# A change to a kernel

A Trainium2 kernel in raw Bass. Each change is traced through the code before it is run; then its result is given, and at the end why.

## The inputs

The reference program's inputs, by name, type and shape:

~~~text
x: float32 [16, 56, 128]
ctx_1024: float32 [16, 1500, 128]
mask_BxSxS2_if1: int32 [16, 56, 1500]
g_xattn: float32 [1]
g_ffn: float32 [1]
L0_xattn_qw: float32 [128, 128]
L0_xattn_qb: float32 [128]
L0_xattn_kw: float32 [128, 128]
L0_xattn_kb: float32 [128]
L0_xattn_vw: float32 [128, 128]
L0_xattn_vb: float32 [128]
L0_xattn_ow: float32 [128, 128]
L0_xattn_ob: float32 [128]
L0_ffn_gate_w: float32 [128, 8]
L0_ffn_bias: float32 [8]
L0_ffn_up_w: float32 [8, 128, 512]
L0_ffn_up_b: float32 [8, 512]
L0_ffn_down_w: float32 [8, 512, 128]
L0_ffn_down_b: float32 [8, 128]
L0_ffn_sw_up: float32 [128, 512]
L0_ffn_sb_up: float32 [512]
L0_ffn_sw_down: float32 [512, 128]
L0_ffn_sb_down: float32 [128]
~~~

## The kernel

This version passes the check below. Parts that the changes do not touch are left out, as marked.

~~~python
from contextlib import ExitStack
import numpy as np
import concourse.bass as bass
from concourse import mybir
ALU = mybir.AluOpType
ACT = mybir.ActivationFunctionType
F32 = mybir.dt.float32
F16 = mybir.dt.float16
I32 = mybir.dt.int32
AX = mybir.AxisListType
P = 128
B, S, D, H = 16, 56, 128, 16
DH = D // H
NK = 1500
HK = NK // 2
KT = 12
KLAST = NK - (KT - 1) * P
PAIRS = H // 2
QW = 2 * S
HQ = H * S
TOK = B * S
TT = TOK // P
MROW = 64
ONEROW = 96
QSPLIT = ONEROW - MROW
NR = S + 1
ROWS = MROW + NR
NCH = 3
CH = 512
NB = 3
VW = DH + 1
CG = 4
CW = 32
HG = 3
WIDE = CG * HG
VPAD = VW * (H - 1) + CW
BIG = 32768.0
E = 8
NE = E + 1
HID = 4 * D
HC = HID // P
EPS = 1e-5
HALF = TOK // 2
W_SCALE = 64.0
TILES = [range(0, 4), range(4, TT)]
HR = 6
READY = (B - 2) * S // P
RSQRT_SEED = float(0x5f375a86)
NORM_OPS = 13
def constants():
    row = np.arange(P)
    group, lane = row // CW, row % CW
    own = (lane[:, None] // VW == np.arange(HG)).astype(np.float32)
    first = group * CW
    den = np.stack([np.where(lane < HG * VW, first + lane // VW * VW, first), first])
    spread = (row[:, None, None] == den[None]).astype(np.float32)
    skip = np.insert(np.eye(S, dtype=np.float32), QSPLIT, 0.0, axis=0)
    mask_row = np.zeros((P, S), np.float32)
# ... lines 59 to 64 left out
    rank = np.tile(np.arange(E, 0, -1, dtype=np.float32), (P, TT))
    return {
        "c_f32": np.concatenate([np.eye(P, dtype=np.float32), spread.reshape(P, 2 * P), own], axis=1),
        "c_rows": mask_row,
# ... lines 69 to 72 left out
def flamingo_kernel(nc, d, out):
    with ExitStack() as ctx:
        def sb(name, shape, dt=F32):
            return ctx.enter_context(nc.sbuf_tensor(name, shape, dt))
        def sem(name):
            return ctx.enter_context(nc.semaphore(name))
# ... lines 79 to 99 left out
        ctxT = sb("ctxT", [P, NB, NK])
        k_raw = sb("k_raw", [P, NK])
        zero = sb("zero", [P, 1])
        k_hi = sb("k_hi", [P, NK], F16)
        k_lo = sb("k_lo", [P, NK], F16)
        keys = sb("keys", [P, NB, PAIRS, NK], F16)
        qrs = sb("qrs", [P, NB, PAIRS, 2, S], F16)
        v_ext = sb("v_ext", [P, NB, KT, VPAD])
        own_pv = sb("own_pv", [P, HG, S])
        sums = sb("sums", [P, 2, S])
        max_part = sb("max_part", [QW, PAIRS, NCH])
        neg_max = sb("neg_max", [QW, PAIRS], F16)
        probs = sb("probs", [P, 4, HQ])
        recip = sb("recip", [P, 2, S])
        attn = sb("attn", [P, 2, TOK])
        ow_rows = sb("ow_rows", [P, 2, D])
        x_tok = sb("x_tok", [P, TT, D])
        o_bias = sb("o_bias", [1, D])
        gate_w = sb("gate_w", [P, E])
        gate_b = sb("gate_b", [P, E])
        up_bias = sb("up_bias", [P, NE * HC])
        up_w = sb("up_w", [P, 2, HID])
        down_w = sb("down_w", [P, 2, HC, D])
        ln_stat = sb("ln_stat", [P, TT, 6])
        ln_mv = sb("ln_mv", [P, TT, 2])
# ... lines 125 to 130 left out
        lnT = xnT = ctxT[:, NB - 1, 0:TOK]
        q_hi, q_lo = [probs[:, x, 0:TOK // 2].bitcast(F16) for x in range(2)]
        score = sb("score", [P, TT, E])
        topv = sb("topv", [P, 2, TT])
# ... lines 135 to 141 left out
        HELD = 5
# ... lines 143 to 146 left out
        bias_p, bias_lo = k_hi[0:2, 0:NE * D], k_lo[0:1, 0:NE * D]
        hid_raw = [probs[:, i, :] for i in range(3)]
        ring = ctx.enter_context(nc.psum_tensor("ring", [P, 3, 512], F32))
        st = ctx.enter_context(nc.psum_tensor("st", [P, 2, 2, 512], F32))
        pv = ctx.enter_context(nc.psum_tensor("pv", [P, 512], F32))
# ... lines 152 to 159 left out
        mask_abs_done any_row_done any_spread any_done mask_ready qrs_made
        k_made k_raw_stored k_hi_made k_lo_made v_made v_stored
        scored max_read max_merged max_turned max_copied
        st_made exps_done pv_done masked pv_read sums_done spread_made recip_done attn_stored
        ffn_consts bias_loaded bias_scaled bias_hi_done bias_lo_done bias_moved
        gates_tanh projected x1_done ffn_stats ffn_step ffn_ln_done xn_turned xn_copied
# ... lines 166 to 170 left out
        ctx_loaded = [sem(f"s_ctx_loaded{u}") for u in range(NB)]
        mask_placed = [sem(f"s_mask_placed{u}") for u in range(NB)]
        keys_placed = [sem(f"s_keys_placed{u}") for u in range(NB)]
        up_loaded = [sem(f"s_up_loaded{u}") for u in range(2)]
        down_loaded = [sem(f"s_down_loaded{u}") for u in range(2)]
        block = ctx.enter_context(nc.Block())
        def turn(k, u):
            return k - u + 2
        def buf(b, off):
            return (b[1] + off) % NB
        def lap(b, off):
            return b[2] + (b[1] + off) // NB
        def known(k, below):
            return isinstance(k, int) and k < below
        def has(k, off):
            return not isinstance(k, int) or 0 <= k + off < B
        def tile_keys(j):
            return P if j < KT - 1 else KLAST
        def chunk(c):
            return slice(c * CH, min((c + 1) * CH, NK))
        def width(c):
            return chunk(c).stop - c * CH
        S_ORDER = ((0, 0), (0, 1), (1, 0), (1, 1), (1, 4), (2, 0), (2, 1), (3, 1), (3, 4), (4, 1), (4, 2), (4, 3),
                   (5, 2), (5, 3), (5, 4), (6, 1), (6, 2), (6, 3), (7, 4), (8, 1), (8, 3), (9, 1), (9, 4), (10, 1))
        S_SLOTS = {place: (m,) for m, place in enumerate(S_ORDER)}
        S_STEPS = [[m for m, place in enumerate(S_ORDER) if place[0] == j] for j in range(KT)]
        SCORES = PAIRS * NCH
        K_STEPS, ANY_STEP, V_STEPS, ATTN_STEP, TURN_STEP = (0, 1, 2), 3, (4, 5, 6), 8, 11
        NORM_STEP, RECIP_STEP = 1, 8
        def sp_load_ctx(sp, k, u):
            sp.dma_start(ctxT[:, u, :], d["ctx"][bass.ds(k, 1), :, :].rearrange("b d k -> d (b k)"))\
                .then_inc(ctx_loaded[u], 16)
        def sp_load_mask(sp, k):
            sp.dma_start(mask_raw[:, :], d["mask"][bass.ds(k, 1), :, :].rearrange("b q k -> q (b k)"))\
                .then_inc(s["mask_loaded"], 16)
        def sp_unit(sp, b):
            k, u, t = b
            if has(k, 3) and not known(k, 0):
                sp.wait_ge(s["v_made"], NCH * (k + 1))
                sp_load_ctx(sp, k + 3, u)
            if has(k, 2):
                w = buf(b, 2)
                sp.wait_ge(s["mask_ready"], k + 3)
                sp.wait_ge(s["mask_abs_done"], k + 3)
                if has(k, 3) and not known(k, -1):
                    sp_load_mask(sp, k + 3)
                if not known(k, 1):
                    sp.wait_ge(s["st_made"], KT * k)
                for h in range(2):
                    for r0, r1 in ((0, QSPLIT), (QSPLIT + 1, NR)):
                        sp.dma_start(keys[MROW + r0:MROW + r1, w, :, h * HK:(h + 1) * HK],
                                     mask_add[MROW * h + r0:MROW * h + r1, :].unsqueeze(1)
                                     .to_broadcast([r1 - r0, PAIRS, HK])).then_inc(mask_placed[w], 16)
                sp.wait_ge(s["k_lo_made"], NCH * (k + 3))
                for r in range(4):
                    sp.dma_start(keys[r:MROW:4, w, :, :], (k_lo if r % 2 else k_hi)[:, :])\
                        .then_inc(keys_placed[w], 16)
        def pe_k(pe, b, c):
            k, u, t = b
            w = buf(b, 2)
            if c == 0:
                pe.wait_ge(ctx_loaded[w], 16 * (lap(b, 2) + 1))
                if has(k, -2):
                    pe.wait_ge(s["recip_done"], k - 1)
                elif not known(k, 0):
                    pe.wait_ge(s["v_stored"], NCH * (k + 1))
                elif not known(k, -1):
                    pe.wait_ge(s["any_done"], 1)
            elif not known(k, -1):
                pe.wait_ge(s["k_raw_stored"], NCH * (k + 1) + c)
            nc.tensor.matmul((first_k[c] if known(k, -1) else misc)[:, 0:width(c)], w_qkv[:, 1, :], ctxT[:, w, chunk(c)],
                             start=True, stop=True).then_inc(s["k_made"], 1)
        def pe_any(pe, b):
            k, u, t = b
            if not known(k, -1):
                pe.wait_ge(s["k_raw_stored"], NCH * (k + 2))
            pe.wait_ge(s["any_row_done"], k + 3)
            nc.tensor.matmul(misc[:, 0:S], ones_h[:, :], any_row[:, :], start=True, stop=True)\
                .then_inc(s["any_spread"], 1)
        def pe_attn(pe, b):
            k, u, t = b
            if has(k, 1):
                pe.wait_ge(s["v_stored"], NCH * (k + 2))
            else:
                pe.wait_ge(s["recip_done"], k - 1)
            pe.wait_ge(s["sums_done"], k)
            for r in range(2):
                mm = nc.tensor.matmul(misc[:, r * S:(r + 1) * S], spread[:, r, :], sums[:, r, :],
                                      start=True, stop=True)
            mm.then_inc(s["spread_made"], 1)
        def pe_v(pe, b, c, half):
            k, u, t = b
            if c == 0 and not half:
                if has(k, 2):
                    pe.wait_ge(s["any_done"], k + 3)
                else:
                    pe.wait_ge(s["recip_done"], k - 1)
            elif not half:
                pe.wait_ge(s["v_stored"], NCH * (k + 1) + c)
            for i in range(2 * half, 2 * half + 2):
                j = 4 * c + i
                m = tile_keys(j)
                mm = nc.tensor.matmul(misc[0:m, i * P:(i + 1) * P], ctxT[:, buf(b, 1), j * P:j * P + m],
                                      w_qkv[:, 2, :], start=True, stop=True)
            if half:
                mm.then_inc(s["v_made"], 1)
        def pe_score(pe, b, m):
            k, u, t = b
            w = buf(b, 1)
            c, p = divmod(m, PAIRS)
            if m == 0:
                pe.wait_ge(s["qrs_made"], k + 2)
                pe.wait_ge(mask_placed[w], 64 * (lap(b, 1) + 1))
                pe.wait_ge(keys_placed[w], 64 * (lap(b, 1) + 1))
            if m >= 2:
                pe.wait_ge(s["max_read"], SCORES * (k + 1) + m - 1)
            elif not known(k, 0):
                pe.wait_ge(s["max_copied"], k + 1)
            nc.tensor.matmul(ring[0:QW, m % 2, 0:width(c)], qrs[0:ROWS, w, p, :, :].rearrange("r h q -> r (h q)"),
                             keys[0:ROWS, w, p, chunk(c)], start=True, stop=True).then_inc(s["scored"], 1)
        def pe_max_row(pe, b):
            k, u, t = b
            pe.wait_ge(s["max_merged"], k + 2)
            for p in range(PAIRS):
                mm = nc.tensor.matmul(ring[ONEROW:ONEROW + 1, p // 4, QW * (p % 4):QW * (p % 4 + 1)],
                                      neg_max[:, p:p + 1], ident_h[:, :], start=True, stop=True)
            mm.then_inc(s["max_turned"], 1)
        def pe_scores_t(pe, b, j):
            k, u, t = b
            m = tile_keys(j)
            if j == 0:
                pe.wait_ge(s["max_copied"], k + 1)
            if j >= 2 or not known(k, 1):
                pe.wait_ge(s["exps_done"], KT * k + j - 1)
            for p in range(PAIRS):
                mm = nc.tensor.matmul(st[0:m, j % 2, p // 4, QW * (p % 4):QW * (p % 4 + 1)],
                                      keys[0:ROWS, u, p, j * P:j * P + m],
                                      qrs[0:ROWS, u, p, :, :].rearrange("r h q -> r (h q)"),
                                      start=True, stop=True)
            mm.then_inc(s["st_made"], 1)
        def pe_pv(pe, b, j):
            k, u, t = b
            m = tile_keys(j)
            pe.wait_ge(s["exps_done"], KT * k + j + 1)
            if j == 0:
                pe.wait_ge(s["v_stored"], NCH * (k + 1))
                if not known(k, 1):
                    pe.wait_ge(s["pv_read"], 2 * k)
            first = [(g, 0) for g in range(CG)] + [(g, 1) for g in range(CG)]
            for g, last in first if j == 0 else PV_ORDER:
                rows = slice(CW * g, CW * (g + 1))
                h, n = (WIDE + g, 1) if last else (HG * g, HG)
                mm = nc.tensor.matmul(pv[rows, last * HG * S:last * HG * S + n * S],
                                      v_ext[0:m, u, j, VW * h:VW * h + CW],
                                      probs[0:m, j % 4, S * h:S * (h + n)],
                                      start=(j == 0 and not last), stop=(j == KT - 1), skip_group_check=True)
            mm.then_inc(s["pv_done"], 1)
        PV_ORDER = ((0, 0), (1, 0), (2, 1), (3, 1), (2, 0), (3, 0), (0, 1), (1, 1))
        LAG = 2
        def pe_pv_pair(pe, b, j):
            k, u, t = b
            if j % 2 and j > LAG and has(k, 0):
                for i in (j - LAG - 1, j - LAG):
                    pe_pv(pe, b, i)
            if j == LAG - 1 and has(k, -1):
                for i in range(KT - LAG, KT):
                    pe_pv(pe, (k - 1, buf(b, -1), None), i)
        def pe_slot(pe, b, j, x):
            if has(b[0], 1):
                for m in S_SLOTS.get((j, x), ()):
                    pe_score(pe, b, m)
        def pe_ready_tiles(pe, k, j):
            if (k, j) == (B - 2, 10):
                pe.wait_ge(s["attn_stored"], B - 2)
                pe_project(pe, GROUPS[0], misc)
            if (k, j) == (B - 1, 0):
                pe.wait_ge(s["x1_done"], 1)
                pe_project(pe, GROUPS[1], misc[:, 0:P * len(GROUPS[1])])
            if (k, j) == (B - 1, 8):
                pe.wait_ge(s["max_copied"], B)
                pe_turn_xn(pe, GROUPS[0])
            if (k, j) == (B - 1, 9):
                pe_turn_xn(pe, GROUPS[1])
        def pe_unit(pe, b):
            k, u, t = b
            for j in range(KT):
                if j in K_STEPS:
                    if has(k, 2):
                        pe_k(pe, b, K_STEPS.index(j))
                    pe_slot(pe, b, j, 0)
                if has(k, 0):
                    pe_scores_t(pe, b, j)
                pe_slot(pe, b, j, 1)
                if k >= B - 2:
                    pe_ready_tiles(pe, k, j)
                if j == ANY_STEP and has(k, 2):
                    pe_any(pe, b)
                if j == ATTN_STEP and has(k, -1):
                    pe_attn(pe, b)
                if j in V_STEPS:
                    if has(k, 1):
                        pe_v(pe, b, V_STEPS.index(j), 0)
                    pe_slot(pe, b, j, 2)
                    if has(k, 1):
                        pe_v(pe, b, V_STEPS.index(j), 1)
                pe_slot(pe, b, j, 3)
                pe_pv_pair(pe, b, j)
                pe_slot(pe, b, j, 4)
                if j == TURN_STEP and has(k, 1):
                    pe_max_row(pe, b)
        def act_k(act, b, c):
            k, u, t = b
            act.wait_ge(s["k_made"], NCH * (k + 2) + c + 1)
            if not known(k, -1):
                act.wait_ge(s["k_lo_made"], NCH * (k + 1) + c + 1)
            nc.scalar.activation(k_raw[:, chunk(c)], misc[:, 0:width(c)], ACT.Identity,
                                 bias=k_bias).then_inc(s["k_raw_stored"], 1)
        def act_v(act, b, c):
            k, u, t = b
            act.wait_ge(s["v_made"], NCH * (k + 1) + c + 1)
            if not known(k, 2):
                act.wait_ge(s["pv_done"], KT * (k - 1))
            src = misc[:, :].rearrange("p (i h w) -> p i h w", i=4, w=DH)
            dst = v_ext[:, buf(b, 1), 4 * c:4 * c + 4, 0:H * VW].rearrange("p i (h w) -> p i h w", w=VW)
            full = 4 if c < NCH - 1 else 3
            op = nc.scalar.activation(dst[:, 0:full, :, 1:VW], src[:, 0:full, :, :], ACT.Copy)
            if c == NCH - 1:
                op = nc.scalar.activation(dst[0:KLAST, 3, :, 1:VW], src[0:KLAST, 3, :, :], ACT.Copy)
            op.then_inc(s["v_stored"], 1)
        def act_max_row(act, b):
            k, u, t = b
            act.wait_ge(s["max_turned"], k + 2)
            nc.scalar.activation(qrs[ONEROW:ONEROW + 1, buf(b, 1), :, :, :]
                                 .rearrange("r (x p) h q -> r x (p h q)", x=2),
                                 ring[ONEROW:ONEROW + 1, 0:2, 0:4 * QW], ACT.Copy).then_inc(s["max_copied"], 1)
        def act_exp(act, b, j):
            k, u, t = b
            m = tile_keys(j)
            act.wait_ge(s["st_made"], KT * k + j + 1)
            if j >= 4 or not known(k, 1):
                act.wait_ge(s["pv_done"], KT * k + j - 3)
            nc.scalar.activation(probs[0:m, j % 4, :].rearrange("p (h c) -> p h c", h=2),
                                 st[0:m, j % 2, :, 0:HQ // 2], ACT.Exp).then_inc(s["exps_done"], 1)
        def act_unit(act, b):
            k, u, t = b
            for j in range(KT):
                if j in K_STEPS and has(k, 2):
                    act_k(act, b, K_STEPS.index(j))
                if has(k, 0):
                    act_exp(act, b, j)
                if j in V_STEPS and has(k, 1):
                    act_v(act, b, V_STEPS.index(j))
                if j == TURN_STEP and has(k, 1):
                    act_max_row(act, b)
        def dve_mask(dve, b):
            k, u, t = b
            dve.wait_ge(s["mask_loaded"], 16 * (k + 3))
            if not known(k, -1):
                dve.wait_ge(mask_placed[buf(b, 1)], 64 * (lap(b, 1) + 1))
            nc.vector.tensor_scalar(mask_add[:, :], mask_raw[:, :], 0.0, -BIG,
                                    ALU.is_equal, ALU.mult).then_inc(s["mask_ready"], 1)
            nc.vector.tensor_reduce(mask_abs[:, :], mask_raw[:, :], AX.X, ALU.max, apply_absolute_value=True)\
                .then_inc(s["mask_abs_done"], 1)
            dve.wait_ge(s["mask_abs_done"], k + 3)
            if not known(k, -1):
                dve.wait_ge(s["any_spread"], k + 2)
            nc.vector.tensor_scalar(any_row[:, :], c_rows[:, :], mask_abs[:, 0:1], 0.0,
                                    ALU.mult, ALU.is_gt).then_inc(s["any_row_done"], 1)
        def dve_any(dve, b):
            k, u, t = b
            dve.wait_ge(s["any_spread"], k + 3)
            if not known(k, -1):
                dve.wait_ge(s["qrs_made"], k + 2)
            nc.vector.scalar_tensor_tensor(out=any_key[:, :, :], in0=misc[:, 0:S].unsqueeze(1).to_broadcast([P, 2, S]),
                                           scalar=1.0, in1=halves[:, :, :], op0=ALU.min,
                                           op1=ALU.mult).then_inc(s["any_done"], 1)
        def dve_max(dve, b, m):
            k, u, t = b
            c, p = divmod(m, PAIRS)
            dve.wait_ge(s["scored"], SCORES * (k + 1) + m + 1)
            nc.vector.tensor_reduce(max_part[:, p, c:c + 1], ring[0:QW, m % 2, 0:width(c)], AX.X,
                                    ALU.max).then_inc(s["max_read"], 1)
        def dve_merge_max(dve, b):
            k, u, t = b
            dve.wait_ge(s["max_read"], SCORES * (k + 2))
            if not known(k, 0):
                dve.wait_ge(s["max_turned"], k + 1)
            nc.vector.tensor_reduce(neg_max[:, :], max_part[:, :, :], AX.X, ALU.max,
                                    negate=True).then_inc(s["max_merged"], 1)
        def dve_norm(dve, b):
            k, u, t = b
            dve.wait_ge(s["pv_done"], KT * k)
            if not known(k, 2):
                dve.wait_ge(s["attn_stored"], k - 1)
            nc.vector.tensor_tensor(own_pv[:, :, :], pv_own, own.unsqueeze(2).to_broadcast([P, HG, S]),
                                    ALU.mult).then_inc(s["pv_read"], 1)
            nc.vector.tensor_copy(sums[:, 1, :], pv_last).then_inc(s["pv_read"], 1)
            dve.wait_ge(s["pv_read"], 2 * k)
            nc.vector.tensor_reduce(sums[:, 0, :], own_pv[:, :, :].rearrange("p i q -> p q i"), AX.X,
                                    ALU.add).then_inc(s["sums_done"], 1)
        def dve_recip(dve, b):
            k, u, t = b
            dve.wait_ge(s["spread_made"], k)
            nc.vector.reciprocal(recip[:, :, :].rearrange("p r q -> p (r q)"),
                                 misc[:, 0:2 * S]).then_inc(s["recip_done"], 1)
        def dve_ready_tiles(dve, j):
            if j == 0:
                dve_x1(dve, 1, misc[:, 0:P * len(GROUPS[1])])
                dve.wait_ge(s["x1_done"], 2)
                dve_x1_stats(dve, 4, READY)
            if j == 2:
                dve_x1_norm(dve, 0, READY, 0)
            if j == 9:
                dve_xn_split(dve, 0)
            if j == 10:
                dve_xn_split(dve, 1)
        def dve_unit(dve, b):
            k, u, t = b
            if known(k, 0):
                dve_mask(dve, b)
            for j in range(KT):
                if j == ANY_STEP and has(k, 1):
                    dve_max(dve, b, S_STEPS[j][0])
                if j == ANY_STEP and has(k, 2):
                    dve_any(dve, b)
                for m in S_STEPS[j][j == ANY_STEP:] if has(k, 1) else ():
                    dve_max(dve, b, m)
                if j == NORM_STEP and has(k, -1):
                    dve_norm(dve, b)
                if k == B - 1:
                    dve_ready_tiles(dve, j)
                if j == RECIP_STEP and has(k, -1):
                    dve_recip(dve, b)
                if j == TURN_STEP - 1 and has(k, 1):
                    dve_merge_max(dve, b)
            if has(k, 3):
                dve_mask(dve, (k + 1, buf(b, 1), lap(b, 1)))
            if k == B - 2:
                dve_x1(dve, 0, misc)
                dve.wait_ge(s["x1_done"], 1)
                dve_x1_stats(dve, 0, 4)
        def pool_keys(pool, b, c):
            k, u, t = b
            pool.wait_ge(s["k_raw_stored"], NCH * (k + 1) + c + 1)
            if c == 0 and not known(k, -1):
                pool.wait_ge(keys_placed[buf(b, 1)], 64 * (lap(b, 1) + 1))
            nc.gpsimd.tensor_tensor(k_hi[:, chunk(c)], k_raw[:, chunk(c)], zero[:, :].to_broadcast([P, width(c)]),
                                    ALU.add).then_inc(s["k_hi_made"], 1)
            pool.wait_ge(s["k_hi_made"], NCH * (k + 2) + c + 1)
            nc.gpsimd.tensor_tensor(k_lo[:, chunk(c)], k_raw[:, chunk(c)], k_hi[:, chunk(c)],
                                    ALU.subtract).then_inc(s["k_lo_made"], 1)
        def pool_queries(pool, b):
            k, u, t = b
            pool.wait_ge(s["any_done"], k + 3)
            if not known(k, 1):
                pool.wait_ge(s["st_made"], KT * k)
            nc.gpsimd.tensor_tensor(qrs[0:ROWS, buf(b, 2), :, :, :],
                                    queries[:, :, k + 2:k + 3, :].to_broadcast([ROWS, PAIRS, 2, S]),
                                    any_key[0:ROWS, :, :].unsqueeze(1).to_broadcast([ROWS, PAIRS, 2, S]),
                                    ALU.mult).then_inc(s["qrs_made"], 1)
        def pool_attn(pool, b):
            k, u, t = b
            pool.wait_ge(s["recip_done"], k)
            nc.gpsimd.tensor_tensor(attn[:, :, bass.ds((k - 1) * S, S)], sums[:, :, :], recip[:, :, :],
                                    ALU.mult).then_inc(s["attn_stored"], 1)
        def pool_unit(pool, b):
            k, u, t = b
            if has(k, 2):
                for c in range(NCH):
                    pool_keys(pool, b, c)
                if k == 0:
# ... lines 542 to 546 left out
            if k == B - 1:
                pool_bias(pool)
            if has(k, -1):
                pool_attn(pool, b)
        FIRST = (-2, -2 % NB, -2 // NB)
        def units(eng, unit, setup={}, first=-1):
            for k in range(first, B):
                if k in setup:
                    setup[k]()
                unit(eng, (k, k % NB, k // NB))
# ... lines 557 to 560 left out
        GROUPS = [range(0, 4), range(4, READY), range(READY, TT)]
        def bank_of(tiles):
            h = tiles[0] // 4
            c = tiles[0] % 4 * P
            return banks[h][:, c:c + P * len(tiles)]
        def columns(tiles):
            return slice(P * tiles[0], P * (tiles[-1] + 1))
        def pe_project(pe, tiles, out):
            for i, t in enumerate(tiles):
                for r in range(2):
                    mm = nc.tensor.matmul(out[:, i * P:(i + 1) * P], attn[:, r, t * P:(t + 1) * P], ow_rows[:, r, :],
                                          start=(r == 0), stop=(r == 1))
            mm.then_inc(s["projected"], 1)
        def pe_turn_xn(pe, tiles):
            for t in tiles:
                pe.wait_ge(s["ffn_ln_done"], t + 1)
                mm = nc.tensor.transpose(banks[t // 4][:, t % 4 * P:(t % 4 + 1) * P], xn[:, t, :], ident)
            mm.then_inc(s["xn_turned"], 1)
        def pe_gate(pe, tiles):
            for t in tiles:
                mm = nc.tensor.matmul(gate_bank[:, t * E:(t + 1) * E], xnT[:, t * P:(t + 1) * P], gate_w[:, :],
                                      start=True, stop=True)
            mm.then_inc(s["gate_made"], 1)
        def dve_x1(dve, g, mix):
            t0, t1 = GROUPS[g][0], GROUPS[g][-1] + 1
            if g == 0:
                dve.wait_ge(s["gates_tanh"], 1)
            dve.wait_ge(s["projected"], g + 1)
            nc.vector.scalar_tensor_tensor(out=x_tok[:, t0:t1, :].rearrange("p t d -> p (t d)"),
                                           in0=mix, scalar=tanh_g[:, 0:1],
                                           in1=x_tok[:, t0:t1, :].rearrange("p t d -> p (t d)"), op0=ALU.mult,
                                           op1=ALU.add).then_inc(s["x1_done"], 1)
        def dve_x1_stats(dve, t0, t1):
            for t in range(t0, t1):
                nc.vector.bn_stats(ln_stat[:, t, :], x_tok[:, t, :]).then_inc(s["ffn_stats"], 1)
            for t in range(t0, t1):
                dve.wait_ge(s["ffn_stats"], t0 + t1)
                nc.vector.bn_aggr(ln_mv[:, t, :], ln_stat[:, t, :]).then_inc(s["ffn_stats"], 1)
        def dve_x1_norm(dve, t0, t1, steps):
            v, y, z = ln_var_eps[:, t0:t1], ln_rstd[:, t0:t1], ln_tmp[:, t0:t1]
            dve.wait_ge(s["ffn_stats"], 2 * t1)
            nc.vector.tensor_scalar(v, ln_mv[:, t0:t1, 1:2].rearrange("p t o -> p (t o)"), EPS, None,
                                    ALU.add).then_inc(s["ffn_step"], 1)
            dve.wait_ge(s["ffn_step"], steps + 1)
            nc.vector.tensor_scalar(z.bitcast(I32), v.bitcast(I32), 1, None,
                                    ALU.logical_shift_right).then_inc(s["ffn_step"], 1)
            dve.wait_ge(s["ffn_step"], steps + 2)
            nc.vector.tensor_scalar(v, v, -0.5, None, ALU.mult).then_inc(s["ffn_step"], 1)
            dve.wait_ge(s["ffn_step"], steps + 3)
            nc.vector.tensor_scalar(y.bitcast(I32), z.bitcast(I32), -1.0, RSQRT_SEED, ALU.mult,
# ... lines 611 to 632 left out
        def dve_xn_split(dve, g):
            cols = columns(GROUPS[g])
            dve.wait_ge(s["xn_turned"], g + 1)
            nc.vector.tensor_copy(xn_p[:, 0, cols], bank_of(GROUPS[g])).then_inc(s["xn_hi_done"], 1)
            nc.vector.tensor_copy(xnT[:, cols], bank_of(GROUPS[g])).then_inc(s["xn_copied"], 1)
            dve.wait_ge(s["xn_hi_done"], g + 1)
            nc.vector.tensor_tensor(xn_p[:, 1, cols], bank_of(GROUPS[g]), xn_p[:, 0, cols],
                                    ALU.subtract).then_inc(s["xn_split"], 1)
        def sp_expert(sp, e):
            v = e % 2
            if e >= 2:
                sp.wait_ge(s["up_split"], e - 1)
            sp.dma_start(up_w[:, v, :], d["up_w"][e, :, :]).then_inc(up_loaded[v], 16)
            if e >= 2:
                sp.wait_ge(s["down_split"], e - 1)
            sp.dma_start(down_w[:, v, :, :], d["down_w"][e, :, :].rearrange("(c i) h -> i c h", c=HC))\
                .then_inc(down_loaded[v], 16)
        def pool_split(pool, e):
            up, down = up_w[:, e % 2, :], down_w[:, e % 2, :, :].rearrange("p c h -> p (c h)")
            if e == 0:
                pool.wait_ge(s["st_made"], KT * (B - 2))
            pool.wait_ge(up_loaded[e % 2], 16 * (e // 2 + 1))
            nc.gpsimd.tensor_scalar(up, up, W_SCALE, None, ALU.mult).then_inc(s["up_scaled"], 1)
            pool.wait_ge(down_loaded[e % 2], 16 * (e // 2 + 1))
            nc.gpsimd.tensor_scalar(down, down, W_SCALE, None, ALU.mult).then_inc(s["down_scaled"], 1)
            pool.wait_ge(s["up_scaled"], e + 1)
            nc.gpsimd.tensor_tensor(split_w[e][:, 0, 0, :], up, zero[:, :].to_broadcast([P, HID]),
# ... lines 660 to 669 left out
        def dve_split(dve, e):
            up, down = up_w[:, e % 2, :], down_w[:, e % 2, :, :].rearrange("p c h -> p (c h)")
            if e == HELD:
                dve.wait_ge(s["st_made"], KT * (B - 1))
            dve.wait_ge(up_loaded[e % 2], 16 * (e // 2 + 1))
            nc.vector.tensor_scalar(split_w[e][:, 0, 0, :], up, W_SCALE, None, ALU.mult).then_inc(s["up_hi_split"], 1)
            dve.wait_ge(down_loaded[e % 2], 16 * (e // 2 + 1))
            nc.vector.tensor_scalar(split_w[e][:, 1, 0, :], down, W_SCALE, None,
# ... lines 678 to 686 left out
        def pool_bias(pool):
            pool.wait_ge(s["bias_loaded"], 16)
            nc.gpsimd.tensor_scalar(down_b, down_b, W_SCALE, None, ALU.mult).then_inc(s["bias_scaled"], 1)
            pool.wait_ge(s["bias_scaled"], 1)
            pool.wait_ge(keys_placed[(B - 1) % NB], 64 * ((B - 1) // NB + 1))
            nc.gpsimd.tensor_tensor(bias_p[0:1, :], down_b, zero[0:1, :].to_broadcast([1, NE * D]),
                                    ALU.add).then_inc(s["bias_hi_done"], 1)
            pool.wait_ge(s["bias_hi_done"], 1)
            nc.gpsimd.tensor_tensor(bias_lo, down_b, bias_p[0:1, :], ALU.subtract).then_inc(s["bias_lo_done"], 1)
        ITEMS = (NE + 2) * HC
        def item(n):
            if n < 2 * HC:
                return 0, n % HC, range(n // HC, n // HC + 1)
            if n >= ITEMS - 2 * HC:
                h = (n - (ITEMS - 2 * HC)) // HC
                return NE - 1, n % HC, range(h, h + 1)
            return n // HC - 1, n % HC, range(2)
        def span(halves):
            return slice(4 * P * halves[0], P * (TILES[halves[-1]][-1] + 1))
# ... lines 706 to 721 left out
        def act_gelu(act, n):
            e, c, halves = item(n)
            cols = span(halves)
            act.wait_ge(s["up_made"], n + 1)
            if n >= 3:
                act.wait_ge(s["hid_lo_done"], n - 2)
            nc.scalar.activation(hid_raw[n % 3][:, cols], st[:, n % 2, :, :].rearrange("p h t -> p (h t)")[:, cols],
                                 ACT.Gelu, bias=up_bias[:, HC * e + c:HC * e + c + 1],
                                 scale=1 / W_SCALE).then_inc(s["gelu_done"], 1)
        def act_hid_hi(act, n):
            cols = span(item(n)[2])
            act.wait_ge(s["gelu_done"], n + 1)
            if n >= HR:
                act.wait_ge(s["down_made"], n - HR + 1)
            nc.scalar.activation(hid[:, n % HR, 0, cols], hid_raw[n % 3][:, cols], ACT.Copy)\
                .then_inc(s["hid_hi_done"], 1)
        def dve_hid_lo(dve, n):
            cols = span(item(n)[2])
            dve.wait_ge(s["hid_hi_done"], n + 1)
            nc.vector.tensor_tensor(hid[:, n % HR, 1, cols], hid_raw[n % 3][:, cols], hid[:, n % HR, 0, cols],
                                    ALU.subtract).then_inc(s["hid_lo_done"], 1)
# ... lines 743 to 767 left out
        def dve_combine(dve, e, halves=range(2)):
            dve.wait_ge(s["down_made"], HC * (e + 2 if e < NE - 1 else NE + 1 + halves[-1]))
            if e:
                dve.wait_ge(s["combined"], e)
# ... lines 772 to 780 left out
        def dve_out_scale(dve, h):
            t0, t1 = TILES[h][0], TILES[h][-1] + 1
            v = tmpv[:, t0:t1]
            dve.wait_ge(s["combined"], NE + h)
            nc.vector.tensor_reduce(v, acc[:, t0:t1, :], AX.X, ALU.max,
                                    apply_absolute_value=True).then_inc(s["out_step"], 1)
            dve.wait_ge(s["out_step"], 4 * h + 1)
            nc.vector.tensor_scalar(v, v, 0.1, 1e-6, ALU.mult, ALU.add).then_inc(s["out_step"], 1)
            dve.wait_ge(s["out_step"], 4 * h + 2)
            nc.vector.reciprocal(v, v).then_inc(s["out_step"], 1)
            dve.wait_ge(s["out_step"], 4 * h + 3)
            nc.vector.tensor_scalar(v, v, tanh_g[:, 1:2], 0.1, ALU.mult, ALU.mult).then_inc(s["out_step"], 1)
        def dve_out(dve, h):
            dve.wait_ge(s["out_step"], 4 * h + 4)
            for t in TILES[h]:
                op = nc.vector.scalar_tensor_tensor(out=x_tok[:, t, :], in0=acc[:, t, :],
                                                    scalar=tmpv[:, t:t + 1], in1=x_tok[:, t, :],
                                                    op0=ALU.mult, op1=ALU.add)
            op.then_inc(s["out_ready"], 1)
# ... lines 800 to 815 left out
        def _(sp):
# ... lines 817 to 824 left out
            def load_second():
                sp_load_ctx(sp, 1, 1)
                sp_load_mask(sp, 1)
                sp.wait_ge(s["q_split"], 2)
                for r in range(4):
                    sp.dma_start(queries[r:MROW:4, :, 2:B, :].rearrange("i p b q -> i p (b q)"),
                                 (q_lo if r >= 2 else q_hi)[:, 2 * S:TOK]).then_inc(s["later_queries_placed"], 16)
                sp.dma_start(ow_rows[:, :, :], d["ow"]).then_inc(s["consts_loaded"], 16)
                sp.dma_start(o_bias[:, :], d["ob"].unsqueeze(0)).then_inc(s["consts_loaded"], 16)
            def load_third():
                sp_load_ctx(sp, 2, 2)
            def load_ffn():
                sp.dma_start(gate_w[:, :], d["gate_w"]).then_inc(s["ffn_consts"], 16)
                sp.dma_start(gate_b[:, :], d["gate_b"].unsqueeze(0).to_broadcast([P, E])).then_inc(s["ffn_consts"], 16)
                sp.dma_start(up_bias[:, :], d["up_b"]).then_inc(s["ffn_consts"], 16)
                sp.dma_start(rank[:, :], d["c_rank"]).then_inc(s["ffn_consts"], 16)
                for e in range(2):
                    sp_expert(sp, e)
            units(sp, sp_unit, {-1: load_second, 0: load_third, 2: load_ffn}, first=-2)
            sp.wait_ge(s["k_lo_made"], NCH * B)
            sp.dma_start(down_b, d["down_b"].rearrange("e h -> (e h)").unsqueeze(0)).then_inc(s["bias_loaded"], 16)
            sp.wait_ge(s["bias_lo_done"], 1)
# ... lines 847 to 855 left out
        NFFN = 4
        SIGMOID_ITEM = HC - 1
        NCONST = 3
        @block.scalar
        def _(act):
# ... lines 861 to 871 left out
            def first_k_hi(c):
                act.wait_ge(s["k_made"], c + 1)
                nc.scalar.activation(k_hi[:, chunk(c)], first_k[c][:, 0:width(c)], ACT.Identity,
                                     bias=k_bias).then_inc(s["k_hi_made"], 1)
            def copy_ln(h):
                w = P * len(TILES[h])
                act.wait_ge(s["ln_turned"], h + 1)
                nc.scalar.activation(lnT[:, 4 * P * h:4 * P * h + w], st[:, 0, h, 0:w],
                                     ACT.Copy).then_inc(s["ln_copied"], 1)
            def split_queries(h):
                cols = slice(HALF * h, HALF * h + HALF)
                act.wait_ge(s["q_scaled"], h + 1)
                nc.scalar.activation(q_hi[:, cols], q_raw[:, cols], ACT.Copy).then_inc(s["q_hi_done"], 1)
# ... lines 885 to 890 left out
            for r in range(4):
# ... lines 892 to 894 left out
                nc.scalar.dma_start(queries[r:MROW:4, :, 0:2, :].rearrange("i p b q -> i p (b q)"),
                                    (q_lo if r >= 2 else q_hi)[:, 0:2 * S]).then_inc(s["queries_placed"], 16)
            split_queries(1)
            def await_placed():
                act.wait_ge(s["later_queries_placed"], 64)
            def squash_gates():
                act.wait_ge(s["ffn_consts"], 16 * NFFN)
                nc.scalar.activation(tanh_g[:, :], gates[:, :], ACT.Tanh).then_inc(s["gates_tanh"], 1)
# ... lines 903 to 911 left out
            def turn_ln(h):
                for i, t in enumerate(TILES[h]):
                    pe.wait_ge(s["ln_done"], t + 1)
                    mm = nc.tensor.transpose(st[:, 0, h, i * P:(i + 1) * P], xn[:, t, :], ident)
                mm.then_inc(s["ln_turned"], 1)
            def make_queries(h):
                pe.wait_ge(s["ln_copied"], h + 1)
                nc.tensor.matmul(st[:, 1, h, 0:HALF], w_qkv[:, 0, :], lnT[:, h * HALF:(h + 1) * HALF],
                                 start=True, stop=True).then_inc(s["q_made"], 1)
# ... lines 921 to 930 left out
            def await_ones():
                pe.wait_ge(s["ones_placed"], 16)
            def fold_bias():
                pe.wait_ge(s["consts_loaded"], 16 * NCONST)
                for r in range(2):
                    mm = nc.tensor.matmul(pv[0:1, 0:D], v_bias[:, r:r + 1], ow_rows[:, r, :],
                                          start=(r == 0), stop=(r == 1))
                mm.then_inc(s["bias_folded"], 1)
                pe.wait_ge(s["q_scaled"], 2)
                pe.wait_ge(s["bias_added"], 1)
# ... lines 941 to 966 left out
        def _(dve):
# ... lines 968 to 974 left out
            def first_k_lo(c):
                dve.wait_ge(s["k_hi_made"], c + 1)
                nc.vector.scalar_tensor_tensor(out=k_lo[:, chunk(c)], in0=first_k[c][:, 0:width(c)], scalar=k_bias,
                                               in1=k_hi[:, chunk(c)], op0=ALU.add,
                                               op1=ALU.subtract).then_inc(s["k_lo_made"], 1)
            def scale_queries(h):
                dve.wait_ge(s["q_made"], h + 1)
                nc.vector.tensor_scalar(q_raw[:, HALF * h:HALF * h + HALF], st[:, 1, h, 0:HALF], q_bias,
                                        float(DH) ** -0.5, ALU.add, ALU.mult).then_inc(s["q_scaled"], 1)
            def split_queries(h):
                cols = slice(HALF * h, HALF * h + HALF)
                dve.wait_ge(s["q_hi_done"], h + 1)
                nc.vector.tensor_tensor(q_lo[:, cols], q_raw[:, cols], q_hi[:, cols],
                                        ALU.subtract).then_inc(s["q_split"], 1)
# ... lines 989 to 1000 left out
            def add_bias():
                dve.wait_ge(s["bias_folded"], 1)
                dve.wait_ge(s["consts_loaded"], 16 * NCONST)
                nc.vector.tensor_tensor(ow_rows[0:1, 0, :], pv[0:1, 0:D], o_bias[:, :],
                                        ALU.add).then_inc(s["bias_added"], 1)
# ... lines 1006 to 1008 left out
            dve_recip(dve, last)
            dve.wait_ge(s["recip_done"], B)
            nc.vector.tensor_tensor(attn[:, :, bass.ds((B - 1) * S, S)], sums[:, :, :], recip[:, :, :],
                                    ALU.mult).then_inc(s["attn_stored"], 1)
# ... lines 1013 to 1027 left out
            def then(op):
                op.then_inc(s["route_step"], 1)
                steps[0] += 1
                dve.wait_ge(s["route_step"], steps[0])
            def over_experts(v):
                return v.unsqueeze(2).to_broadcast([P, TT, E])
            rank3 = rank[:, :].rearrange("p (t e) -> p t e", e=E)
            def pick_top(r, chosen, n):
                then(nc.vector.tensor_reduce(topv[:, r, :], score[:, :, :], AX.X, ALU.max))
                then(nc.vector.tensor_tensor(tmp[:, :, :], score[:, :, :], over_experts(topv[:, r, :]), ALU.is_equal))
                dve_hid_lo(dve, n)
                then(nc.vector.tensor_tensor(tmp[:, :, :], tmp[:, :, :], rank3, ALU.mult))
                then(nc.vector.tensor_reduce(tmpv[:, :], tmp[:, :, :], AX.X, ALU.max))
                dve_hid_lo(dve, n + 1)
                then(nc.vector.tensor_tensor(chosen[:, :, :], tmp[:, :, :], over_experts(tmpv[:, :]), ALU.is_equal))
            def weigh(r, chosen):
                then(nc.vector.scalar_tensor_tensor(out=topv[:, r, :], in0=topv[:, r, :], scalar=1 / W_SCALE,
                                                    in1=tmpv[:, :], op0=ALU.mult, op1=ALU.mult))
                then(nc.vector.tensor_tensor(chosen[:, :, :], chosen[:, :, :], over_experts(topv[:, r, :]), ALU.mult))
# ... lines 1047 to 1082 left out
        def _(pool):
            nc.gpsimd.memset(zero[:, :], 0.0).then_inc(s["zero_set"], 1)
            pool.wait_ge(s["zero_set"], 1)
            nc.gpsimd.memset(queries[MROW:ROWS, :, :, :], 1.0).then_inc(s["query_ones_set"], 1)
            pool.wait_ge(s["queries_placed"], 64)
            pool.wait_ge(s["query_ones_set"], 1)
            pool_queries(pool, FIRST)
            units(pool, pool_unit)
_INS = {
    "x": "x", "ob": "L0_xattn_ob", "gate_w": "L0_ffn_gate_w", "gate_b": "L0_ffn_bias",
}
def kernel(**inputs):
# ... lines 1095 to 1104 left out
    half, lane8, pair = m // 64, m // PAIRS % DH, m % PAIRS
# ... lines 1106 to 1129 left out
    for k, a in arrays.items():
        feeds["in_" + k] = a
        aps[k] = nc.dram_tensor("in_" + k, a.shape, mybir.dt.from_np(a.dtype), kind="ExternalInput").ap()
    out = nc.dram_tensor("out_0", (B, S, D), F32, kind="ExternalOutput").ap()
# ... lines 1134 to 1137 left out
~~~

## The check

Each version is built for the chip and then run in the instruction-level simulator with its race detector on. The run must end, and the outputs must be finite and agree with the reference within bounds. A version can fail by a data race, a semaphore race, a deadlock, NaN or inf, wrong values, a read of memory that it has not written, or a refusal by the build. The simulator fills memory that was never written with NaN and refuses most reads of bytes that still belong to an earlier tile. The race detector takes semaphore waits and drains, with what follows from them, as order. Queue order serves between TensorE's matmuls and transposes, except in the row-tile case below; on another engine it does not order a compute instruction's write after an earlier compute instruction's read, whatever the distance. It also counts as data races, when nothing orders them, two engines on one PSUM bank and 32-partition quadrant, reads included; two matmuls from different row tiles of one tiling mode into one bank and quadrant; and two Pool instructions in which different Q7 cores both read or both write the same 16 partitions, the cores being counted from each operand's start partition. A wait on an engine's compute instruction covers its earlier compute instructions. Most reads of SBUF or PSUM bytes last written under another tensor's name are refused, padding included.

## Change 1, to the kernel above

~~~diff
--- before.py
+++ after.py
@@ -33,6 +33,8 @@
 CW = 32
 HG = 3
 WIDE = CG * HG
+PB = 8
+QUAD = 4
 VPAD = VW * (H - 1) + CW
 BIG = 32768.0
 E = 8
@@ -109,7 +111,7 @@
         sums = sb("sums", [P, 2, S])
         max_part = sb("max_part", [QW, PAIRS, NCH])
         neg_max = sb("neg_max", [QW, PAIRS], F16)
-        probs = sb("probs", [P, 4, HQ])
+        probs = sb("probs", [P, PB, HQ])
         recip = sb("recip", [P, 2, S])
         attn = sb("attn", [P, 2, TOK])
         ow_rows = sb("ow_rows", [P, 2, D])
@@ -180,6 +182,8 @@
             return (b[1] + off) % NB
         def lap(b, off):
             return b[2] + (b[1] + off) // NB
+        def slot(k, j):
+            return (KT * k + j) % PB
         def known(k, below):
             return isinstance(k, int) and k < below
         def has(k, off):
@@ -190,13 +194,14 @@
             return slice(c * CH, min((c + 1) * CH, NK))
         def width(c):
             return chunk(c).stop - c * CH
-        S_ORDER = ((0, 0), (0, 1), (1, 0), (1, 1), (1, 4), (2, 0), (2, 1), (3, 1), (3, 4), (4, 1), (4, 2), (4, 3),
-                   (5, 2), (5, 3), (5, 4), (6, 1), (6, 2), (6, 3), (7, 4), (8, 1), (8, 3), (9, 1), (9, 4), (10, 1))
+        S_ORDER = ((0, 0), (0, 1), (1, 0), (1, 1), (1, 4), (2, 0), (2, 1), (3, 0), (3, 1), (3, 4), (4, 1), (5, 1), (5, 2),
+                   (6, 1), (6, 2), (6, 3), (7, 1), (7, 4), (8, 1), (8, 3), (9, 1), (9, 2), (10, 1), (10, 2))
         S_SLOTS = {place: (m,) for m, place in enumerate(S_ORDER)}
         S_STEPS = [[m for m, place in enumerate(S_ORDER) if place[0] == j] for j in range(KT)]
         SCORES = PAIRS * NCH
-        K_STEPS, ANY_STEP, V_STEPS, ATTN_STEP, TURN_STEP = (0, 1, 2), 3, (4, 5, 6), 8, 11
-        NORM_STEP, RECIP_STEP = 1, 8
+        K_STEPS, ANY_STEP, ATTN_STEP, TURN_STEP = (0, 1, 2), 3, 8, 11
+        V_STEPS = {4: ((0, 0),), 5: ((0, 1),), 6: ((1, 0), (1, 1)), 9: ((2, 0),), 10: ((2, 1),)}
+        NORM_STEP, RECIP_STEP = 3, 8
         def sp_load_ctx(sp, k, u):
             sp.dma_start(ctxT[:, u, :], d["ctx"][bass.ds(k, 1), :, :].rearrange("b d k -> d (b k)"))\
                 .then_inc(ctx_loaded[u], 16)
@@ -232,7 +237,7 @@
                 pe.wait_ge(ctx_loaded[w], 16 * (lap(b, 2) + 1))
                 if has(k, -2):
                     pe.wait_ge(s["recip_done"], k - 1)
-                elif not known(k, 0):
+                if not known(k, 0):
                     pe.wait_ge(s["v_stored"], NCH * (k + 1))
                 elif not known(k, -1):
                     pe.wait_ge(s["any_done"], 1)
@@ -250,7 +255,7 @@
         def pe_attn(pe, b):
             k, u, t = b
             if has(k, 1):
-                pe.wait_ge(s["v_stored"], NCH * (k + 2))
+                pe.wait_ge(s["v_stored"], NCH * (k + 1) + 2)
             else:
                 pe.wait_ge(s["recip_done"], k - 1)
             pe.wait_ge(s["sums_done"], k)
@@ -267,6 +272,8 @@
                     pe.wait_ge(s["recip_done"], k - 1)
             elif not half:
                 pe.wait_ge(s["v_stored"], NCH * (k + 1) + c)
+                if c == 2 and has(k, -1):
+                    pe.wait_ge(s["recip_done"], k)
             for i in range(2 * half, 2 * half + 2):
                 j = 4 * c + i
                 m = tile_keys(j)
@@ -322,19 +329,21 @@
                 h, n = (WIDE + g, 1) if last else (HG * g, HG)
                 mm = nc.tensor.matmul(pv[rows, last * HG * S:last * HG * S + n * S],
                                       v_ext[0:m, u, j, VW * h:VW * h + CW],
-                                      probs[0:m, j % 4, S * h:S * (h + n)],
+                                      probs[0:m, slot(k, j), S * h:S * (h + n)],
                                       start=(j == 0 and not last), stop=(j == KT - 1), skip_group_check=True)
             mm.then_inc(s["pv_done"], 1)
         PV_ORDER = ((0, 0), (1, 0), (2, 1), (3, 1), (2, 0), (3, 0), (0, 1), (1, 1))
-        LAG = 2
-        def pe_pv_pair(pe, b, j):
-            k, u, t = b
-            if j % 2 and j > LAG and has(k, 0):
-                for i in (j - LAG - 1, j - LAG):
+        LAG = QUAD
+        def pe_pv_quad(pe, b, j):
+            k, u, t = b
+            if j % QUAD < QUAD - 1:
+                return
+            if j == QUAD - 1 and has(k, -1):
+                for i in range(KT - QUAD, KT):
+                    pe_pv(pe, (k - 1, buf(b, -1), None), i)
+            if j > QUAD and has(k, 0):
+                for i in range(j - 2 * QUAD + 1, j - QUAD + 1):
                     pe_pv(pe, b, i)
-            if j == LAG - 1 and has(k, -1):
-                for i in range(KT - LAG, KT):
-                    pe_pv(pe, (k - 1, buf(b, -1), None), i)
         def pe_slot(pe, b, j, x):
             if has(b[0], 1):
                 for m in S_SLOTS.get((j, x), ()):
@@ -354,10 +363,9 @@
         def pe_unit(pe, b):
             k, u, t = b
             for j in range(KT):
-                if j in K_STEPS:
-                    if has(k, 2):
-                        pe_k(pe, b, K_STEPS.index(j))
-                    pe_slot(pe, b, j, 0)
+                if j in K_STEPS and has(k, 2):
+                    pe_k(pe, b, K_STEPS.index(j))
+                pe_slot(pe, b, j, 0)
                 if has(k, 0):
                     pe_scores_t(pe, b, j)
                 pe_slot(pe, b, j, 1)
@@ -367,14 +375,13 @@
                     pe_any(pe, b)
                 if j == ATTN_STEP and has(k, -1):
                     pe_attn(pe, b)
-                if j in V_STEPS:
+                for i, (c, half) in enumerate(V_STEPS.get(j, ())):
                     if has(k, 1):
-                        pe_v(pe, b, V_STEPS.index(j), 0)
-                    pe_slot(pe, b, j, 2)
-                    if has(k, 1):
-                        pe_v(pe, b, V_STEPS.index(j), 1)
-                pe_slot(pe, b, j, 3)
-                pe_pv_pair(pe, b, j)
+                        pe_v(pe, b, c, half)
+                    pe_slot(pe, b, j, 2 + i)
+                if j not in V_STEPS:
+                    pe_slot(pe, b, j, 3)
+                pe_pv_quad(pe, b, j)
                 pe_slot(pe, b, j, 4)
                 if j == TURN_STEP and has(k, 1):
                     pe_max_row(pe, b)
@@ -407,9 +414,9 @@
             k, u, t = b
             m = tile_keys(j)
             act.wait_ge(s["st_made"], KT * k + j + 1)
-            if j >= 4 or not known(k, 1):
-                act.wait_ge(s["pv_done"], KT * k + j - 3)
-            nc.scalar.activation(probs[0:m, j % 4, :].rearrange("p (h c) -> p h c", h=2),
+            if KT * k + j >= PB:
+                act.wait_ge(s["pv_done"], KT * k + j - PB + 1)
+            nc.scalar.activation(probs[0:m, slot(k, j), :].rearrange("p (h c) -> p h c", h=2),
                                  st[0:m, j % 2, :, 0:HQ // 2], ACT.Exp).then_inc(s["exps_done"], 1)
         def act_unit(act, b):
             k, u, t = b
@@ -418,8 +425,9 @@
                     act_k(act, b, K_STEPS.index(j))
                 if has(k, 0):
                     act_exp(act, b, j)
-                if j in V_STEPS and has(k, 1):
-                    act_v(act, b, V_STEPS.index(j))
+                for c, half in V_STEPS.get(j, ()):
+                    if half and has(k, 1):
+                        act_v(act, b, c)
                 if j == TURN_STEP and has(k, 1):
                     act_max_row(act, b)
         def dve_mask(dve, b):
~~~

### Trace

1. Diff hunk by hunk.
- Constants PB=8 and QUAD=4.
- `probs` goes from 4 to 8 slots of 3584 B.
- `slot(k, j)` is a global index mod 8.
- `S_ORDER` is re-placed; ATTN_STEP stays 8; `V_STEPS` becomes a map of (chunk, half) with chunk 2 at steps 9 and 10; NORM_STEP goes from 1 to 3.
- `pe_k`: the `v_stored` wait is now added to the `recip_done` wait.
- `pe_attn`: waits for two V chunks instead of three.
- `pe_v`: chunk 2 waits `recip_done` k.
- `pe_pv`/`pe_pv_quad`: new slots, and PV in quads at steps 3, 7, 11.
- `pe_unit`: slot 0 at every step, V halves by map.
- `act_exp`: new slot and `pv_done` wait.
- `act_unit`: `act_v` only after a second half.

2. `probs` reuse. Exp n = 12k+j writes slot n%8 and waits `pv_done` >= n-7, which means PV n-8 is finished. For n=7 there is no wait and the slot is fresh; n=8 waits 1; the last, n=191, waits 184. Reader and writer both use `slot(k, j)` and `0:m` (m=92 at j=11). The count is right. Growth is 14336 B; many allocations are left out, so a total cannot be formed.

3. Does the quad order deadlock? At the end of unit k-1, PV 4..7 have been issued, so `pv_done` reaches 12k-4. Exps up to 12k+3 may run, and `pe_scores_t` may reach j=5. At j=3 the PE issues PV 8..11 of k-1, giving 12k; exps up to j=7 follow. At j=7 it issues PV 0..3, needing exp 3 and `pv_read` 2k. `dve_norm` at step 3 supplies `pv_read` after `pv_done` 12k. At j=11, PV 7 needs exp 7, which needs 12k. Nothing circular. The final tail after unit 15 lies in left-out lines; the retained name `LAG` now equals 4.

4. Score places: 2+3+2+3+1+2+3+2+2+2+2 = 24 = SCORES. Step 4 has slot 2 but no slot 3, and uses only (4,1). Steps 5, 9, 10 use 1 and 2; step 6 uses 1, 2, 3; step 8 uses 1 and 3 and is not a V step. Every place is reached. At step 3 the DVE takes m=7, then `dve_any`, then m=8, 9, then norm; the PE emits 7, 8, `pe_any`, the quad, 9, and score 9 waits only for maxima through 7. This agrees.

5. `misc` in a middle unit, k=5. K chunks 0..2 at steps 0..2, any at 3, V chunk 0 at 4 and 5 (waits `any_done` 8), chunk 1 at 6 (waits `v_stored` 19). Attention at 8 waits `v_stored` 20, which `act_v` reaches at ACT step 6. The reciprocal reads at DVE step 8; chunk 2 at 9 waits `recip_done` 5; its second half is at 10. Next unit's `pe_k` waits `v_stored` 21. Each handover of the bank has a wait.

6. `misc` at k=14, where `has(k, 2)` is false. `pe_v` chunk 0 waits only `recip_done` 13, though chunk 2 of unit 13 was read later by `act_v`. Is that read covered? `pe_scores_t` at (14,4) waits `exps_done` 171, and exp(14,2) is after `act_v`(13,2) on ACT; a wait on an engine's compute instruction covers its earlier compute instructions. That wait settles it.

7. `misc` at k=14, steps 9 and 10. `has(14, 1)` holds, so V for batch 15 is made. At step 9, `pe_v(pe, b, 2, 0)` writes `misc` columns 0:256 (key tiles 8 and 9). At step 10 the order in `pe_unit` is slot 0, `pe_scores_t`, slot 1, then `if k >= B - 2: pe_ready_tiles(pe, k, j)`, and only afterwards the V halves. `pe_ready_tiles` matches `(k, j) == (B - 2, 10)` and calls `pe_project(pe, GROUPS[0], misc)`: four tiles of 128 columns, all 512, with `start=True` first. Its only wait, `attn_stored` 14, follows `recip_done` 14 and says nothing of chunk 2. So the projection overwrites the first half of chunk 2 before any read. Then `pe_v(pe, b, 2, 1)` overwrites columns 256:512 on the used partitions, destroying projected tiles 2 and 3 before `dve_x1`.

8. Are the readers of that bank ordered? `act_v`(14,2) waits `v_made` 48 and reads `misc`. `dve_x1(dve, 0, misc)` at the end of DVE unit 14 waits `gates_tanh` 1 and `projected` 1 and reads the same bank. The DVE has by then consumed score 23, at place (10,2), issued after the second V half, so the PE write precedes the DVE read. For ACT, the PE's latest exp wait before score 23 is `exps_done` 12*14+9 = 177, covering exp(14,8); `act_v`(14,2) comes after exp(14,10). `max_merged` and `max_read` are DVE's own. No printed wait orders the ACT read against the DVE read. The Trainium skill's PSUM page says two engines touching one bank and quadrant collide, reads against reads included; the check counts it as a data race. The place where `squash_gates` runs is left out; only a run in ACT's unit 15 would let `gates_tanh` cover the read, and it could sit anywhere from unit 2's constant load on.

9. Before unit 15's projection into `misc`, `pe_scores_t` at (15,0) waits `max_copied` 16, set by `act_max_row` after `act_v`(14,2). That pair is ordered. `pe_attn` in unit 15 waits `sums_done` 15, after `dve_x1(dve, 1, ...)` on the DVE. That one is ordered as well.

10. Weighing. Two faults share one cause: the group 0 projection at (14,10) now falls inside V chunk 2's use of `misc`. Wrong values are certain on every schedule, but finite and compared only at the end of the run. The unordered ACT and DVE reads of one bank are met during the run by the race detector, unless the unseen place of `gates_tanh` orders them. The forecast is a data race on the `misc` bank, with wrong values as the alternative.

Verdict before the run: it fails with a data race (chance of passing: 3 in 100).

### Result

The version failed with a data race.

~~~text
PsumBankConflict: PSUM bank conflict (core 0): DVE READ(ring) and the earlier Activation READ(ring) both use PSUM bank 2, partitions 0-31, and nothing orders them: the earlier instruction is Activation instruction #323 and engine DVE is only synchronized with Activation instructions through #319.
Prior Instruction I-1223 : ACT Activation out=[dt.float32@v_ext_set+1838:[[6012, 92], [9, 16], [1, 8]]] in=[dt.float32@ring_set+1408:[[1536, 92], [1, 128]], 0, 1, 0] func=ActivationFunctionType.Copy  update:S[s_v_stored]++1
Current Instruction I-8841 : DVE TensorScalarPtr wait:S[s_projected]>=1 out=[dt.float32@x_tok_set:[[896, 128], [1, 512]]] in=[dt.float32@ring_set+1024:[[1536, 128], [1, 512]], dt.float32@tanh_g_set:[[2, 128], [1, 1]], dt.float32@x_tok_set:[[896, 128], [1, 512]]] op0=AluOpType.mult reverse0=False op1=AluOpType.add reverse1=False apply_transpose=False is_tensor_scalar_addr=False is_scalar_tensor_tensor=True is_tensor_tensor_scan=False negate_second_output=False  update:S[s_x1_done]++1
~~~

## Trying a fix

Steps 7 and 8 found it: the message's DVE read is `dve_x1(dve, 0, misc)`, its Activation read is `act_v` for chunk 2, and PSUM bank 2 is `misc`. A repair can project after step 10's second half, once `v_stored` reaches `NCH * B` = 48.

~~~diff
--- before.py
+++ after.py
@@ -350,6 +350,7 @@
                     pe_score(pe, b, m)
         def pe_ready_tiles(pe, k, j):
-            if (k, j) == (B - 2, 10):
+            if (k, j) == (B - 2, KT - 1):
                 pe.wait_ge(s["attn_stored"], B - 2)
+                pe.wait_ge(s["v_stored"], NCH * B)
                 pe_project(pe, GROUPS[0], misc)
             if (k, j) == (B - 1, 0):
~~~

At (14,11) both V halves are issued, and `v_stored` 48 puts the ACT read before the projection; `projected` 1 carries that order to the DVE. The wait needs exp(14,10), hence `pv_done` 171, while the quad at step 7 supplies 172, so no cycle forms. The DVE reaches `dve_x1` only after its maxima and merge. The remaining risk is the left-out tail after unit 15, with `LAG` 4 and the reuse of `probs`, which this failure hid. Chance of passing: 84 in 100.

The patched version passed the check.

The run confirms that no fault is left in the check, the left-out tail included; the patched version was not run on a chip. The patch cures both the unordered reads and the overwrite between the halves, with one wait and one step's move. It gives up the projection's place at step 10: at step 11 the PE now waits there for the copy of chunk 2. The rest of the change stays, and no other place needs mending.

## Why change 1 failed

The deciding rule is in the check and in the Trainium skill's PSUM page: two engines on one bank and 32-partition quadrant need an order, reads included. Before the change, chunk 2 was made at step 6, and `pe_attn` waited for `NCH * (k + 2)`, so its copy came before the reciprocal and the projection.

A chip is harmed: TensorE completes matmuls in order, so the overwrites corrupt both results whatever the timing (not run on a chip), and overlapping reads raise `PSUM_COLLISION`.

The trace in hindsight. The forecast was right. Step 8 decided it: `exps_done` 12*14+9 = 177 reaches exp (14,8), four ACT instructions before the reported copy, which agrees with #319 and #323.

Steps 2, 4 and 5 hold: the slot waits (1 at n=8, 184 at n=191), the 24 score places and the `misc` waits at k=5 recount as written.

Step 8's doubt about the left-out place of `squash_gates` is settled as far as needed: `gates_tanh` did not order the read. Step 7's overwrite is reported by no message, since the run stopped before its outputs were compared, but the printed issue order shows it. The patched version does not have it, because the projection is issued at step 11, after both halves, and waits until chunk 2 is stored.

To carry over. When a producer is moved later in a loop that shares one PSUM bank, trace the last iterations where extra work borrows that bank. Check that every engine reading it still has a wait chain to the moved reader, and that no matmul lands between the moved halves.
